# A change to a kernel

A Trainium2 kernel in raw Bass. Each change is traced through the code before it is run; then its result is given, and at the end why.

## The inputs

From the reference program:

~~~python
kernel_name = 'mk_xattn_ffn_d4_seqx_r8_915dc6'
~~~

The reference program's inputs, by name, type and shape:

~~~text
x: float32 [16, 128, 256]
ctx_2048: float32 [16, 128, 256]
mask_Bx1x2048_fk1: float32 [16, 1, 256]
L0_xattn_encoding: float32 [2, 1, 1, 256, 8]
L0_xattn_Wq: float32 [128, 128]
L0_xattn_bq: float32 [128]
L0_xattn_Wk: float32 [128, 128]
L0_xattn_bk: float32 [128]
L0_xattn_Wv: float32 [128, 128]
L0_xattn_bv: float32 [128]
L0_xattn_Wm: float32 [128, 128]
L0_xattn_bm: float32 [128]
L0_ffn_gate_w: float32 [32, 256]
L0_ffn_w1: float32 [32, 256, 176]
L0_ffn_w2: float32 [32, 176, 256]
L0_ffn_w3: float32 [32, 256, 176]
L0_ffn_sw1: float32 [256, 352]
L0_ffn_sw2: float32 [352, 256]
L0_ffn_sw3: float32 [256, 352]
L1_xattn_ln_w: float32 [256]
L1_xattn_ln_b: float32 [256]
L1_xattn_wq: float32 [2048, 256]
L1_xattn_wq_scale: float32 []
L1_xattn_q_in_scale: float32 [256]
L1_xattn_wqx: float32 [2048, 256]
L1_xattn_wqx_scale: float32 []
L1_xattn_qx_in_scale: float32 [256]
L1_xattn_wk: float32 [1024, 256]
L1_xattn_wk_scale: float32 []
L1_xattn_k_in_scale: float32 [256]
L1_xattn_wv: float32 [1024, 256]
L1_xattn_wv_scale: float32 []
L1_xattn_v_in_scale: float32 [256]
L1_xattn_w_kv_x: float32 [2048, 256]
L1_xattn_qln_w: float32 [128]
L1_xattn_qln_b: float32 [128]
L1_xattn_kln_w: float32 [128]
L1_xattn_kln_b: float32 [128]
L1_xattn_qxln_w: float32 [128]
L1_xattn_qxln_b: float32 [128]
L1_xattn_kxln_w: float32 [128]
L1_xattn_kxln_b: float32 [128]
L1_xattn_wproj: float32 [256, 4096]
L1_xattn_proj_w_scale: float32 []
L1_xattn_proj_in_scale: float32 []
L1_xattn_proj_smooth: float32 [4096]
L1_ffn_Wr: float32 [256, 8]
L1_ffn_Wg: float32 [8, 256, 256]
L1_ffn_Wu: float32 [8, 256, 256]
L1_ffn_Wd: float32 [8, 256, 256]
L2_ffn_w_gate: float32 [1024, 256]
L2_ffn_w_up: float32 [1024, 256]
L2_ffn_w_down: float32 [256, 1024]
L2_ffn_ln_weight: float32 [1024]
L3_xattn_Wq: float32 [128, 128]
L3_xattn_bq: float32 [128]
L3_xattn_Wk: float32 [128, 128]
L3_xattn_bk: float32 [128]
L3_xattn_Wv: float32 [128, 128]
L3_xattn_bv: float32 [128]
L3_ffn_w1: float32 [682, 256]
L3_ffn_w3: float32 [682, 256]
L3_ffn_w2: float32 [256, 682]
~~~

## The kernel

This version passes the check below. Parts that the changes do not touch are left out, as marked.

~~~python
from contextlib import ExitStack
import numpy as np
import concourse.bass as bass
from concourse import mybir
F32 = mybir.dt.float32
BF16 = mybir.dt.bfloat16
U16 = mybir.dt.uint16
U32 = mybir.dt.uint32
ALU = mybir.AluOpType
ACT = mybir.ActivationFunctionType
AX = mybir.AxisListType
P = 128
B = 16
D = 256
DC = D // P
BANK = 512
EPS = 1e-5
# ... lines 18 to 20 left out
N_EXP, TOP_K, CAP, INTER = 32, 6, 256, 176
SLOTS = N_EXP * CAP
# ... lines 23 to 28 left out
class Count:
    def __init__(self, sem, base, unit):
        self.sem, self.base, self.unit = sem, base, unit
    def at(self, n):
        return self.base + n * self.unit
class Signals:
    def __init__(self, nc, ctx):
        self.nc, self.ctx, self.shared, self.ends = nc, ctx, {}, {}
        self.taken = {}
    def begin(self):
        self.taken = {}
    def new(self, name):
        sem = self.ctx.enter_context(self.nc.semaphore(name))
        self.ends[sem] = 0
        return sem
    def claim(self, name, n, unit=1, own=False):
        if own:
            sem = self.new(name)
        else:
            words = name.split("_")
            kind = words[1] if words[1] in ("d", "p", "v", "a", "g") else words[0]
            pool, at = self.shared.setdefault(kind, []), self.taken.get(kind, 0)
            if at == len(pool):
                pool.append(self.new(f"{name}_{len(pool)}"))
            sem = pool[at]
            self.taken[kind] = at + 1
        c = Count(sem, self.ends[sem], unit)
        self.ends[sem] += n * unit
        return c
class Chain:
    def __init__(self, engine, sem):
        self.engine, self.sem, self.n = engine, sem, 0
    def mark(self, instruction):
        instruction.then_inc(self.sem, 1)
        self.n += 1
        return self.n
    def after(self, n=None):
        self.engine.wait_ge(self.sem, self.n if n is None else n)
class Core:
    def __init__(self, nc, ctx, A, out):
        self.nc, self.ctx, self.A, self.out = nc, ctx, A, out
        self.sig = Signals(nc, ctx)
        self.bank = [ctx.enter_context(nc.psum_tensor(f"bank{i}", [P, BANK], F32)) for i in range(8)]
        self.X = self.sb("X", [P, B, D])
# ... lines 73 to 85 left out
        self.stages = 0
        sem = lambda n: self.sig.claim(n, 0, own=True).sem
# ... lines 88 to 90 left out
    def sb(self, name, shape, dt=F32, ctx=None):
        return (ctx or self.ctx).enter_context(self.nc.sbuf_tensor(name, shape, dt))
# ... lines 93 to 106 left out
class Load(Stage):
    def __init__(self, k, whole=False):
        self.k, self.whole = k, whole
# ... lines 110 to 133 left out
class Store(Stage):
    def __init__(self, k):
        self.k = k
# ... lines 137 to 147 left out
    for hd in (8, 16):
# ... lines 149 to 161 left out
class TernaryWeights:
    PIECE = 768
    def __init__(self, k, names, width, count, least):
        self.k, self.names, self.width, self.count, self.least = k, names, width, count, least
        self.pieces = [(i, min(self.PIECE, width - i)) for i in range(0, width, self.PIECE)]
    def allocate(self, ctx):
        s = lambda name, shape, dt=F32: self.k.sb(f"{self.names[0]}_{name}", shape, dt, ctx)
        self.w = s("wf", [P, 3, self.width])
        self.w16 = s("w16", [P, 3, self.width], BF16)
        self.sums_, self.sum, self.m, self.inv = s("sums", [P, 3, len(self.pieces)]), s("sum", [P, 3]), s("m", [P, 3]), s("inv", [P, 3])
    def signals(self):
        claim = self.k.sig.claim
        self.d_w = claim("t_d_w", 3, 16)
        self.v_sum = claim("t_v_sum", 1)
        self.v_w16 = claim("t_v_w16", 1)
# ... lines 177 to 179 left out
    def sums(self, v):
# ... lines 181 to 188 left out
        v.tensor_reduce(self.sum[:, :], self.sums_[:, :, :], AX.X, ALU.add).then_inc(self.v_sum.sem, 1)
    def total(self, t, ps):
        t.wait_ge(self.v_sum.sem, self.v_sum.at(1))
# ... lines 192 to 212 left out
                    c.mark(x)
                yield
# ... lines 215 to 222 stand in the diff
        self.NS = self.heads // self.J
        self.ROWS, self.MROWS = 6 * hd, 9 * (layer == 3)
        self.scale = float(hd) ** -0.5
        self.NH = B * self.heads
        self.NST = 3 if layer != 2 else 6
        self.NV = 5 if layer != 2 else 9
        self.NB = 2 if layer != 2 else 4
        self.ctx = ExitStack()
        self.order()
# ... lines 232 to 268 left out
    def allocate(self):
        k, layer, heads = self.k, self.layer, self.heads
# ... lines 271 to 276 left out
        self.V1 = s("V1", [P, self.NV, 2, heads, 32])
# ... lines 278 to 285 left out
        self.cut = k.nc.dram_tensor(f"cut_{layer}", (B, 2, P, 6, D), BF16, kind="Internal").ap()
        self.o_out = k.nc.dram_tensor(f"o_{layer}", (B, heads, 32, D), F32, kind="Internal").ap()
        self.r_out = k.nc.dram_tensor(f"r_{layer}", (B, heads, D), F32, kind="Internal").ap()
# ... lines 289 to 301 left out
    def signals(self):
        claim, NH, layer = self.k.sig.claim, self.NH, self.layer
# ... lines 304 to 312 left out
        self.d_row = [claim(f"a_d_row{i}", NH // 16 * self.J, 16) for i in range(2)]
# ... lines 314 to 319 left out
        self.g_V = claim("a_g_V", 2 * self.NV)
# ... lines 321 to 330 left out
    def loads(self, b):
        i, J = b % self.NST, self.J
        loads = []
        for w, stack in enumerate((self.stack_q, self.stack_k)):
            rows = self.cut[b, w].rearrange("(s j d) c n -> j (d c) s n", j=J, d=self.hd)
# ... lines 336 to 342 left out
    def rows(self, h, more=0):
# ... lines 344 to 346 left out
        A, layer = self.k.A, self.layer
# ... lines 348 to 388 left out
    def rows_of_ones(self, sp):
        sp.wait_ge(self.v_one.sem, self.v_one.at(1))
        for i in range(self.NST):
            for j in range(self.J):
                row = 64 * j + self.ROWS + self.MROWS
                sp.dma_start(self.stack_k[row:row + self.NX, i, :, :],
                             self.one16[:, :].unsqueeze(1).to_broadcast([self.NX, self.NS, D])).then_inc(self.d_one.sem, 16)
    def load_ctx(self, sp, b):
# ... lines 397 to 403 left out
        sp.dma_start(dst, self.k.A["ctx"][:, b, :]).then_inc(self.d_ctx[i].sem, 16)
    def store_cut(self, sp, b):
# ... lines 406 to 409 left out
        sp.dma_start(self.cut[b, 0, :, 0:3, :], q[:, 0:1, :].to_broadcast([P, 3, D])).then_inc(d.sem, 16)
        sp.dma_start(self.cut[b, 1, :, 0:3, :], kk[:, :, :]).then_inc(d.sem, 16)
        sp.dma_start(self.cut[b, 0, :, 3:5, :], q[:, 1:2, :].to_broadcast([P, 2, D])).then_inc(d.sem, 16)
# ... lines 413 to 426 left out
    def load_share(self, sp, b):
# ... lines 428 to 431 left out
        rows = self.o_out[b][:, self.hd, :].rearrange("h (c w) -> h c w", c=P // self.heads)
        sp.dma_start(self.share[:, i, :], rows).then_inc(self.d_share[i].sem, 16)
# ... lines 434 to 437 left out
    def load_O(self, sp, b):
# ... lines 439 to 442 left out
        sp.dma_start(self.num[:, i, :], self.o_out[b][:, 0:self.hd, :]).then_inc(self.d_or[i].sem, 16)
        sp.dma_start(self.den[:, i, :], self.r_out[b].unsqueeze(1).to_broadcast([self.heads, self.hd, D])).then_inc(self.d_or[i].sem, 16)
# ... lines 445 to 456 left out
    def scores(self, t, h, w):
# ... lines 458 to 465 left out
        if second:
# ... lines 467 to 469 left out
            if w % 8 == 0:
                t.wait_ge(self.d_row[g % 2].sem, self.d_row[g % 2].at((g // 2 + 1) * self.J))
            if w >= 3:
                t.wait_ge(self.a_exp.sem, self.a_exp.at(w - 2))
        for n in range(2):
            if first:
                rows, slot = self.rows(h)
# ... lines 477 to 481 left out
            if second:
                rows, slot = self.rows(w, self.NX)
# ... lines 484 to 512 left out
    def side_matmuls(self, t, what, at):
        k, layer, i = self.k, self.layer, at % self.NB
        ps = self.side_bank(t, (what, at))
        if what == "T":
            self.ternary.total(t, ps).then_inc(self.p_m.sem, 1)
# ... lines 518 to 543 left out
    def dve(self, v):
# ... lines 545 to 547 left out
        for t in self.steps():
# ... lines 549 to 556 left out
            if t == 61 and self.ternary:
                self.ternary.means(v, self.filled(v, ("T", 0))).then_inc(self.v_m.sem, 1)
# ... lines 559 to 598 left out
        g, at = divmod(h, 8)
# ... lines 600 to 607 left out
    def side_vectors(self, v, t):
        k, layer, X, c = self.k, self.layer, self.k.X, self.k.dve
        at = self.starts(t, 0)
        if at is not None:
            gain = self.scale if layer == 2 else 1.0
# ... lines 613 to 618 stand in the diff
            c.after()
            v.tensor_scalar(m[:, 2:3], m[:, 1:2], EPS, gain ** -2, ALU.add, ALU.mult).then_inc(self.v_var.sem, 1)
        at = self.starts(t, 4)
# ... lines 622 to 627 left out
                v.wait_ge(self.p_m.sem, self.p_m.at(self.uses["X" if layer == 0 else "Q", at - self.NB] + 1))
            dst = self.QK[:, i, 0, :] if layer == 2 else self.xn[:, i, :]
            v.tensor_scalar(dst, X[:, at, :], m[:, 0:1], m[:, 3:4], ALU.subtract, ALU.mult).then_inc(self.v_x.sem, 1)
        for w, what, after in ((1, "C", 7), (0, "X", 10)):
# ... lines 632 to 640 left out
        at = self.starts(t, 9)
# ... lines 642 to 648 left out
        at = self.ended(t, self.VALUES + 14)
# ... lines 650 to 659 left out
        at = self.ended(t, self.SUM)
# ... lines 661 to 669 left out
        at = self.ended(t, self.SUM + 3)
# ... lines 671 to 694 left out
        for side, rows in enumerate(([(0, 0), (0, 0), (0, 0), (1, 0), (1, 0), (2, 0), None, None, None],
                                     [(0, 1), (1, 1), (2, 1), (0, 1), (1, 1), (0, 1), (0, 2), (1, 2), (2, 2)])):
# ... lines 697 to 704 left out
    def copy_maxima(self, a, g):
        a.wait_ge(self.p_m.sem, self.p_m.at(self.uses["N", g] + 1))
        if g >= 2:
            a.wait_ge(self.d_row[g % 2].sem, self.d_row[g % 2].at(g // 2 * self.J))
        a.copy(self.nm_T[:, g % 2, :], self.k.bank[7][0:8 * self.NX, 0:P].bitcast(BF16)).then_inc(self.a_nm.sem, 1)
    def store_maxima(self, a, g):
        b, first = divmod(8 * g, self.heads)
# ... lines 712 to 716 left out
        for j in range(self.J):
            row = 64 * j + self.ROWS + self.MROWS
            a.dma_start(self.stack_q[row:row + self.NX, b % self.NST, slots, :],
                        self.nm_T[j * n * self.NX:(j + 1) * n * self.NX, g % 2, :]).then_inc(self.d_row[g % 2].sem, 16)
# ... lines 721 to 728 stand in the diff
            a.copy(self.V1[:, i, :, :, 0:self.hd], ps[:, 0:D].rearrange("p (n h d) -> p n h d", n=2, h=self.heads)).then_inc(self.a_V.sem, 1)
            return
        for n in range(2):
            x = a.activation(self.V1[:, i, n, :, 0:self.hd], ps[:, n * P:(n + 1) * P].rearrange("p (h d) -> p h d", h=self.heads),
# ... lines 733 to 742 left out
    def first_part(self, a, b):
# ... lines 744 to 751 left out
        if b >= self.NB:
            a.wait_ge(self.d_cut[i].sem, self.d_cut[i].at(5 * (b // self.NB)))
# ... lines 754 to 764 stand in the diff
            at = self.starts(t, 0)
            if at is not None:
# ... lines 767 to 772 stand in the diff
                    g.wait_ge(self.v_m.sem, self.v_m.at(self.by_dve[what, at] + 1))
                    x, y = self.QK[:, at % self.NB, w, :], self.t1[:, at % self.NB, w, :]
# ... lines 775 to 785 left out
            at = self.ended(t, self.SUM + 2)
# ... lines 787 to 792 stand in the diff
        part = [self.nm_part[:, i, :, :, j, :] for j in range(self.NX)]
# ... lines 794 to 803 left out
class Combine:
    def __init__(self, k):
        self.k = k
    def allocate(self, ctx):
        self.slot = self.k.sb("slot", [P, B, TOP_K], U32, ctx)
        self.wts = self.k.sb("wts", [P, B, 8], F32, ctx)
    def signals(self):
        claim = self.k.sig.claim
        self.d_row = [claim(f"c_d_row{j}", B, 16, own=True) for j in range(TOP_K)]
        self.v_add = claim("c_v_add", B * TOP_K, own=True)
    def gather(self, g, rows, b, j):
        if b:
            g.wait_ge(self.v_add.sem, self.v_add.at(TOP_K * (b - 1) + j + 1))
        at = bass.IndirectOffsetOnAxis(ap=self.slot[:, b, j:j + 1], axis=0)
        g.indirect_dma_start(rows[:, j, :], None, self.k.obuf, at, bounds_check=SLOTS, oob_is_err=False).then_inc(self.d_row[j].sem, 16)
    def add(self, v, rows, b, j):
        X = self.k.X
        v.wait_ge(self.d_row[j].sem, self.d_row[j].at(b + 1))
        if j:
            v.wait_ge(self.v_add.sem, self.v_add.at(TOP_K * b + j))
        v.scalar_tensor_tensor(X[:, b, :], rows[:, j, :], self.wts[:, b, j:j + 1], X[:, b, :], ALU.mult, ALU.add).then_inc(self.v_add.sem, 1)
class Fp8Weights:
# ... lines 826 to 829 left out
    def __init__(self, k):
        self.k = k
        self.cuts = [(j, c_, col) for j, (name, at, width) in enumerate(self.PARTS)
                     for c_ in range(DC) for col in range(at, at + width, self.STG)]
    def allocate(self, ctx):
        s = lambda name, shape, dt=F32: self.k.sb(f"f_{name}", shape, dt, ctx)
        self.lnwb = s("lnwb", [P, 2, D])
        self.ins, self.rins = s("ins", [P, 4, DC]), s("rins", [P, 4, DC])
        self.hln = s("hln", [P, 8])
        self.ws, self.ws2, self.wins = s("ws", [P, 6]), s("ws2", [P, 6]), s("wins", [P, 4, DC])
        self.smooth, self.rsmooth = s("smooth", [P, 2 * HEADS1]), s("rsmooth", [P, 2 * HEADS1])
        self.w3 = s("w3", [P, 3, DC, self.NW], BF16)
        self.wkv, self.wmean = s("wkv", [P, DC, 2 * self.NK]), s("wmean", [P, DC, GROUPS1])
    def allocate_staging(self, ctx):
        s = lambda name, n: self.k.sb(f"f_{name}", [P, n, self.STG], F32, ctx)
        self.stage, self.rest = s("stage", 2), s("rest", 3)
        self.mean = self.k.sb("f_mean", [P, 2, self.STG // HD1], F32, ctx)
    def signals(self):
        claim, n = self.k.sig.claim, len(self.cuts)
        self.d_par, self.v_par = claim("f_d_par", 6, 16), claim("f_v_par", 1)
        self.d_kv = claim("f_d_kv", 1, 16)
        self.d_st = [claim(f"f_d_st{i}", n // 2, 16) for i in range(2)]
        self.a_scaled, self.v_centred, self.a_w0, self.v_rest, self.a_w1, self.v_w2 = (
            claim(f"f_{x}", n) for x in ("a_scaled", "v_centred", "a_w0", "v_rest", "a_w1", "v_w2"))
    def load_parameters(self, sp):
        A = self.k.A
# ... lines 856 to 859 left out
    def load(self, sp, n):
# ... lines 861 to 863 left out
        sp.dma_start(self.stage[:, n % 2, :], self.k.A["w_in"][:, c_, col:col + self.STG]).then_inc(self.d_st[n % 2].sem, 16)
# ... lines 865 to 881 left out
        for at in (0, 4):
# ... lines 883 to 895 left out
        a.activation(x, x, ACT.Copy, scale=self.wins[:, j, c_:c_ + 1]).then_inc(self.a_scaled.sem, 1)
# ... lines 897 to 925 left out
TILES = SLOTS // P
class MoeTop6(Stage):
    NG = 4
# ... lines 929 to 935 left out
    def __init__(self, k, combine, fp8):
        self.k, self.combine, self.fp8 = k, combine, fp8
        self.ctx = ExitStack()
    def allocate(self):
        k, NG = self.k, self.NG
# ... lines 941 to 944 left out
        with ExitStack() as c:
            s = lambda name, shape, dt=F32: k.sb(f"m_{name}", shape, dt, c)
# ... lines 947 to 950 left out
            self.ex, self.total = s("ex", [P, NG, N_EXP]), s("total", [P, N_EXP])
# ... lines 952 to 958 stand in the diff
            self.keep, self.where = s("keep", [P, NG, N_EXP]), s("where", [P, NG, N_EXP])
            self.slotf = s("slotf", [P, B, TOP_K])
# ... lines 961 to 963 left out
        with ExitStack() as c:
            s = lambda name, shape, dt=F32: k.sb(f"m_{name}", shape, dt, c)
# ... lines 966 to 969 left out
        self.rows_out = k.obuf[0:SLOTS, :].rearrange("(e s p) d -> e p s d", e=N_EXP, p=P)
        self.signals()
    def signals(self):
        claim, G = self.k.sig.claim, self.GROUPS
# ... lines 974 to 976 left out
        self.v_hot, self.p_who, self.v_who, self.v_token = claim("m_v_hot", G), claim("m_p_who", G + 1), claim("m_v_who", G), claim("m_v_token", 1)
# ... lines 978 to 987 left out
        self.d_oe = [claim(f"m_d_oe{r}", E // 2, 16) for r in range(2)]
# ... lines 989 to 993 left out
    def sp(self, sp):
        A = self.k.A
# ... lines 996 to 999 left out
        sp.dma_start(self.count[:, :], A["c_count"]).then_inc(self.d_par.sem, 16)
        sp.dma_start(self.lane[:, :], A["c_lane"]).then_inc(self.d_par.sem, 16)
# ... lines 1002 to 1096 left out
    def tokens(self, t, g):
        ps = self.k.bank[0]
        t.wait_ge(self.v_hot.sem, self.v_hot.at(g + 1))
# ... lines 1100 to 1160 left out
        for ps, at, w, done in ((pa[:, 0:CAP], 0, P, None), (pa[0:self.W13 - 2 * P, CAP:2 * CAP], 2 * P, self.W13 - 2 * P, self.p_ea),
                                (pb[:, 0:CAP], P, P, self.p_eb)):
# ... lines 1163 to 1178 left out
    def dve(self, v):
        k, c, X, G = self.k, self.k.dve, self.k.X, self.GROUPS
        for n in range(3):
            self.moments(v, n)
            if n:
                self.normalise(v, n - 1)
# ... lines 1185 to 1191 stand in the diff
        self.choose(v, 0)
        self.slots(v, 0)
# ... lines 1194 to 1241 left out
        at = slice(bs[0], bs[-1] + 1)
# ... lines 1243 to 1248 left out
    def spread(self, a, n):
        return a.unsqueeze(len(a.shape)).to_broadcast(list(a.shape) + [n])
    def weights(self, v, g):
        c, NG = self.k.dve, self.NG
# ... lines 1253 to 1258 left out
        v.tensor_tensor(e, lg, self.spread(ntop[:, sl, 0], N_EXP), ALU.subtract).then_inc(self.v_lg.sem, 1)
    def choose(self, v, g):
        c, NG = self.k.dve, self.NG
# ... lines 1262 to 1289 left out
    def slots(self, v, g):
        c, NG = self.k.dve, self.NG
        sl = slice(NG * g, NG * (g + 1))
        slot, hot = self.combine.slot, self.hot
# ... lines 1294 to 1301 left out
        c.mark(v.tensor_tensor(hot[:, :, :, :], hot[:, :, :, :], self.where[:, :, :].unsqueeze(2).to_broadcast([P, NG, TOP_K, N_EXP]),
                               ALU.mult))
        c.after()
        c.mark(v.tensor_reduce(self.slotf[:, sl, :], hot[:, :, :, :], AX.X, ALU.add))
        c.after()
        v.tensor_scalar(slot[:, sl, :], self.slotf[:, sl, :], float(SLOTS), None, ALU.add).then_inc(self.v_slot.sem, 1)
    def places(self, v, g):
# ... lines 1309 to 1314 stand in the diff
        c.mark(v.tensor_scalar(self.cut[:, 0, :, :], slot, 7, None, ALU.logical_shift_right))
        c.mark(v.tensor_scalar(self.cut[:, 1, :, :], slot, P - 1, None, ALU.bitwise_and))
# ... lines 1317 to 1334 stand in the diff
        v.wait_ge(self.p_who.sem, self.p_who.at(g + 1))
# ... lines 1336 to 1356 left out
        X, b = self.k.X, 4 * g + 2 * pair
# ... lines 1358 to 1370 left out
    def expert_copy(self, v, e):
        i = e % 2
        v.wait_ge(self.p_ed.sem, self.p_ed.at(e + 1))
        if e >= 2:
            v.wait_ge(self.d_oe[i].sem, self.d_oe[i].at(e // 2))
        v.tensor_copy(self.oe[:, i, :, :].rearrange("p s d -> p (s d)"), self.k.bank[4 + i][:, :]).then_inc(self.v_oe.sem, 1)
    def act(self, a):
# ... lines 1378 to 1404 left out
        for i in range(2):
            a.wait_ge(self.d_oe[i].sem, self.d_oe[i].at(N_EXP // 2))
# ... lines 1407 to 1433 left out
    def store(self, a, e):
        i = e % 2
        a.wait_ge(self.v_oe.sem, self.v_oe.at(e + 1))
        a.dma_start(self.rows_out[e], self.oe[:, i, :, :]).then_inc(self.d_oe[i].sem, 16)
    def pool(self, g):
# ... lines 1439 to 1445 left out
        for e in range(N_EXP):
# ... lines 1447 to 1449 left out
            for s_ in range(2):
# ... lines 1451 to 1466 stand in the diff
        self.xn, self.xnT = s("xn", [P, B, D]), s("xnT", [P, 2, DC, NG, P])
        self.wr, self.expert = s("wr", [P, DC, NE]), s("expert", [P, N_EXP])
        self.count, self.lane = s("count", [P, P]), s("lane", [P, 1])
# ... lines 1470 to 1480 stand in the diff
        self.in_tile, self.at_place = s("in_tile", [P, B, 2, 2, NT], BF16), s("at_place", [P, B, 2, P], BF16)
        self.who, self.listed, self.token = s("who", [2 * NT, P]), s("listed", [P, 2, NT]), s("token", [P, NT], U32)
        self.ownf, self.own = s("ownf", [1, NT]), s("own", [1, NT], mybir.dt.int32)
        self.stats, self.mv, self.rstd = s("stats", [P, B, 6]), s("mv", [P, B, 2]), s("rstd", [P, B])
# ... lines 1485 to 1509 stand in the diff
        sp.dma_start(self.expert[:, :], A["c_expert"]).then_inc(self.d_par.sem, 16)
        sp.dma_start(self.trif[:, :], A["c_tri"]).then_inc(self.d_par.sem, 16)
        sp.dma_start(self.count[:, :], A["c_count"]).then_inc(self.d_par.sem, 16)
        sp.dma_start(self.lane[:, :], A["c_lane"]).then_inc(self.d_par.sem, 16)
# ... lines 1514 to 1520 left out
        for j in range(self.NT):
            r = j % self.RO
            sp.wait_ge(self.v_oe.sem, self.v_oe.at(j + 1))
            sp.dma_start(self.rows_out[j * P:(j + 1) * P, :], self.oe[:, r, :]).then_inc(self.d_oe[r].sem, 16)
    def pe(self, t):
# ... lines 1526 to 1535 left out
        t.wait_ge(self.v_own.sem, self.v_own.at(1))
        own = {}
# ... lines 1538 to 1577 left out
    def totals(self, t):
        t.matmul(self.k.bank[6][:, 0:self.NE], self.ones16[:, :], self.before[:, B, :], start=True, stop=True).then_inc(self.p_all.sem, 1)
    def tokens(self, t):
        n, last = 2 * self.NT, 2 * B - 1
        t.wait_ge(self.v_hot.sem, self.v_hot.at(1))
# ... lines 1583 to 1589 left out
    def rows_T(self, t, j):
        ps = self.k.bank[j % 2]
        t.wait_ge(self.d_xe[j % self.RX].sem, self.d_xe[j % self.RX].at(j // self.RX + 1))
# ... lines 1593 to 1633 left out
    def dve(self, v):
# ... lines 1635 to 1649 left out
        for i in range(self.NT + 3):
            if 0 <= i - 1 < self.NT:
                self.product(v, i - 1)
            if i >= 3:
# ... lines 1654 to 1661 stand in the diff
        for b in bs:
            c.mark(v.bn_stats(self.stats[:, b, :], X[:, b, :]))
# ... lines 1664 to 1678 left out
        c, X = self.k.dve, self.k.X
# ... lines 1680 to 1686 left out
    def choose(self, v, g):
        c, NE, NG, top, pr = self.k.dve, self.NE, self.NG, self.top, self.pr
# ... lines 1689 to 1698 left out
        v.tensor_tensor(pr[:, 0, sl], top[:, sl, 1], top[:, sl, 0], ALU.subtract).then_inc(self.v_df.sem, 1)
# ... lines 1700 to 1723 left out
    def slots(self, v, g):
        c, NG, NE, sl = self.k.dve, self.NG, self.NE, slice(4 * g, 4 * g + 4)
# ... lines 1726 to 1730 left out
        v.tensor_copy(self.slot[:, sl, :], self.slotf[:, sl, :]).then_inc(self.v_slot.sem, 1)
# ... lines 1732 to 1738 left out
    def counting(self, *shape):
        n = self.count[:, 0:shape[-1]]
        for _ in shape[1:]:
            n = n.unsqueeze(1)
        return n.to_broadcast([P] + list(shape))
    def spread(self, a, n):
        return a.unsqueeze(len(a.shape)).to_broadcast(list(a.shape) + [n])
    def layout(self, v):
        c, NE, NT = self.k.dve, self.NE, self.NT
        n, before = self.tiles[:, 0, :], self.tiles[:, 1, :]
        v.wait_ge(self.p_all.sem, self.p_all.at(1))
        v.tensor_scalar(n, self.k.bank[6][:, 0:NE], (P - 1) / 2.0, 1.0 / P, ALU.add, ALU.mult).then_inc(self.v_all.sem, 1)
        v.wait_ge(self.v_all.sem, self.v_all.at(1))
# ... lines 1752 to 1758 left out
    def list_tokens(self, v):
        c, NT, tile = self.k.dve, self.NT, self.in_tile
# ... lines 1761 to 1770 left out
        v.tensor_scalar(tile[:, :, :, 0, :], tile[:, :, :, 0, :], self.lane[:, 0:1], None, ALU.mult).then_inc(self.v_hot.sem, 1)
        self.owners(v)
        v.wait_ge(self.p_who.sem, self.p_who.at(1))
        v.tensor_copy(self.who[:, :], self.k.bank[7][0:2 * NT, 0:P]).then_inc(self.v_who.sem, 1)
        v.wait_ge(self.p_list.sem, self.p_list.at(1))
        v.tensor_copy(self.listed[:, :, :].rearrange("p m n -> p (m n)"), self.k.bank[6][:, 0:2 * NT]).then_inc(self.v_list.sem, 1)
        v.wait_ge(self.v_list.sem, self.v_list.at(1))
        v.scalar_tensor_tensor(self.token[:, :], self.listed[:, 1, :], float(P), self.listed[:, 0, :], ALU.mult,
                               ALU.add).then_inc(self.v_token.sem, 1)
    def owners(self, v):
        c, NE, NT = self.k.dve, self.NE, self.NT
        c.mark(v.tensor_tensor(self.past[:, :, :], self.incl[0:1, 0:NE - 1].unsqueeze(1).to_broadcast([1, NT, NE - 1]),
                               self.count[0:1, 0:NT].unsqueeze(2).to_broadcast([1, NT, NE - 1]), ALU.is_le))
        c.after()
        c.mark(v.tensor_reduce(self.ownf[:, :], self.past[:, :, :], AX.X, ALU.add))
        c.after()
# ... lines 1787 to 1794 stand in the diff
        c.mark(v.reciprocal(pr[:, 2, :], pr[:, 0, :]))
        c.after()
        c.mark(v.tensor_tensor(pr[:, 3, :], pr[:, 1, :], pr[:, 2, :], ALU.mult))
# ... lines 1798 to 1807 left out
    def copy_out(self, v, j):
        r = j % self.RO
        v.wait_ge(self.p_dn.sem, self.p_dn.at(j + 1))
# ... lines 1811 to 1823 stand in the diff
                self.copy_T(a, g)
            if g >= 1:
                self.exp(a, g - 1)
        for i in range(self.NT + 2):
            if i < self.NT:
                self.copy_rows(a, i)
            if 0 <= i - 1 < self.NT:
# ... lines 1831 to 1841 left out
    def exp(self, a, g):
        sl = slice(self.NG * g, self.NG * (g + 1))
        a.wait_ge(self.v_df.sem, self.v_df.at(g + 1))
        a.activation(self.pr[:, 1, sl], self.pr[:, 0, sl], ACT.Exp).then_inc(self.a_df.sem, 1)
    def copy_rows(self, a, j):
        a.wait_ge(self.p_xT.sem, self.p_xT.at(j + 1))
        if j >= self.RT:
            a.wait_ge(self.p_up.sem, self.p_up.at(j - self.RT + 1))
        a.copy(self.xeT[:, j % self.RT, :, :].rearrange("p c t -> p (c t)"), self.k.bank[j % 2][:, 0:D]).then_inc(self.a_xT.sem, 1)
# ... lines 1851 to 1860 left out
    def pool(self, g):
# ... lines 1862 to 1867 left out
        for j in range(self.NT):
            r = j % self.RX
            if j >= self.RX:
                g.wait_ge(self.p_xT.sem, self.p_xT.at(j - self.RX + 1))
# ... lines 1872 to 1888 stand in the diff
        self.k, self.ternary = k, ternary
        self.ctx = ExitStack()
    def allocate(self):
        I = self.I
        s = lambda name, shape, dt=F32: self.k.sb(f"b_{name}", shape, dt, self.ctx)
        self.lnw = s("lnw", [P, I])
        self.wgate, self.wup = (self.ternary.w16[:, j, :].rearrange("p (c i) -> p c i", c=DC) for j in range(2))
        self.wdown = self.ternary.w16[:, 2, :].rearrange("p (c d) -> p c d", c=self.IC)
        self.stats, self.mv = s("stats", [P, B, 6]), s("mv", [P, B, 4])
        self.xn, self.xq, self.xqT = s("xn", [P, 2, D]), s("xq", [P, 2, D], BF16), s("xqT", [P, 3, D], BF16)
        self.sc = s("sc", [P, B, 12])
        self.sil, self.h, self.sq = s("sil", [P, 2, BANK]), s("h", [P, 4, I]), s("sq", [P, I])
        self.hq, self.hqT = s("hq", [P, 2, I], BF16), s("hqT", [P, 2, I], BF16)
        self.signals()
    def signals(self):
        claim = self.k.sig.claim
        self.d_par = claim("d_par", 1, 16)
        self.v_var, self.g_pow = claim("v_var", B), claim("g_rstd", B)
        self.v_rx, self.a_rx, self.v_xq, self.p_xT, self.a_xT = (claim(n, B) for n in ("b_v_rx", "b_a_rx", "b_v_xq", "p_tr", "a_T"))
        self.p_ua, self.p_ub, self.a_sil, self.v_h = (claim(n, 2 * B) for n in ("p_ua", "p_ub", "a_sg", "v_h"))
        self.a_sq, self.v_ms, self.g_ms = (claim(n, B) for n in ("b_a_sq", "b_v_ms", "b_g_ms"))
        self.v_rh, self.a_rh, self.v_hq, self.p_hT, self.a_hT = (claim(n, B) for n in ("b_v_rh", "b_a_rh", "b_v_hq", "b_p_hT", "b_a_hT"))
        self.p_dn, self.v_dn = claim("p_dn", B), claim("v_dn", B)
# ... lines 1912 to 1916 left out
    def pe(self, t):
        t.wait_ge(self.ternary.v_w16.sem, self.ternary.v_w16.at(1))
# ... lines 1919 to 1961 left out
        k, c, X, sc, wm = self.k, self.k.dve, self.k.X, self.sc, self.ternary.m
# ... lines 1963 to 2079 left out
class TernaryFfn(Stage):
    NG, HT = 4, HT3
    def __init__(self, k, ternary):
        self.k, self.ternary = k, ternary
        self.ctx = ExitStack()
    def allocate(self):
        HT = self.HT
        s = lambda name, shape, dt=F32: self.k.sb(f"t_{name}", shape, dt, self.ctx)
        w16 = self.ternary.w16
        self.w1, self.w3 = (w16[:, j, :].rearrange("p (c i) -> p c i", c=DC) for j in range(2))
        self.w2 = w16[:, 2, :].rearrange("p (c d) -> p c d", c=HT)
        self.stats, self.mv, self.rstd = s("stats", [P, B, 6]), s("mv", [P, B, 2]), s("rstd", [P, B])
        self.xn, self.xf, self.xr = s("xn", [P, B, D]), s("xf", [P, 2, DC, BANK]), s("xr", [P, DC, BANK])
        self.xs, self.gs = s("xs", [P, 2, 3, DC, BANK], BF16), s("gs", [P, 2, 3, HT, BANK], BF16)
        self.sg, self.gf, self.gr = s("sg", [P, 2, BANK]), s("gf", [P, 3, BANK]), s("gr", [P, 3, BANK])
        self.signals()
    def signals(self):
        claim, NG, HT = self.k.sig.claim, self.NG, self.HT
        self.v_var, self.g_rstd, self.v_n = claim("v_var", 1), claim("g_rstd", 1), claim("v_n", B)
        self.p_tr, self.a_T = claim("p_tr", B // 2), claim("a_T", B // 2)
        self.a_x0, self.v_x1, self.a_x1, self.v_x2 = (claim(n, NG) for n in ("t_a_x0", "t_v_x1", "t_a_x1", "t_v_x2"))
        self.p_ua, self.p_ub, self.a_sg, self.v_g = (claim(n, NG * HT) for n in ("p_ua", "p_ub", "a_sg", "v_h"))
        self.a_g0, self.v_g1, self.a_g1, self.v_g2 = (claim(n, NG * HT) for n in ("t_a_g0", "t_v_g1", "t_a_g1", "t_v_g2"))
        self.p_dn, self.v_dn = claim("p_dn", 2 * NG), claim("v_dn", 2 * NG)
# ... lines 2104 to 2107 left out
    def pe(self, t):
        self.transposes(t, 0, 0)
        self.transposes(t, 0, 1)
        t.wait_ge(self.ternary.v_w16.sem, self.ternary.v_w16.at(1))
# ... lines 2112 to 2151 left out
        c, X = self.k.dve, self.k.X
# ... lines 2153 to 2178 left out
        X, c = self.k.X, self.k.dve
# ... lines 2180 to 2211 left out
    def add(self, v, g, pair):
        X, b = self.k.X, 4 * g + 2 * pair
        x = X[:, b:b + 2, :].rearrange("p b d -> p (b d)")
        v.wait_ge(self.p_dn.sem, self.p_dn.at(2 * g + pair + 1))
        v.scalar_tensor_tensor(x, self.k.bank[4 + pair][:, :], self.ternary.m[:, 2:3], x, ALU.mult, ALU.add).then_inc(self.v_dn.sem, 1)
# ... lines 2217 to 2268 left out
class Fp8Attention(Stage):
# ... lines 2270 to 2279 left out
    def __init__(self, k, combine, fp8):
        self.k, self.combine, self.fp8 = k, combine, fp8
        self.ctx = ExitStack()
# ... lines 2283 to 2305 left out
    def kind(item):
# ... lines 2307 to 2321 left out
    def allocate(self):
# ... lines 2323 to 2333 left out
        self.rows = s("rows", [P, TOP_K, D])
# ... lines 2335 to 2338 left out
    def signals(self):
        claim, NU = self.k.sig.claim, self.NU
        count = {c: sum(self.kind(x) == c for x in self.items) for c in "NVO"}
        self.d_pj = claim("f_d_pj", 8, 16, own=True)
        self.d_ctx = [claim(f"a_d_ctx{i}", B // 2, 16) for i in range(2)]
        self.v_eps = claim("f_v_eps", 1)
        self.v_var, self.g_rstd, self.v_n = claim("v_var", 2 * B), claim("g_rstd", 2 * B), claim("v_n", B)
        self.v_zm, self.g_z, self.v_z = (claim(f"f_{n}", B) for n in ("v_zm", "g_z", "v_z"))
        self.p_turn, self.a_turn = claim("p_tr", len(self.turn_of)), claim("a_T", len(self.turn_of))
        self.p_pj = claim("p_ua", len(self.items))
        self.a_sq, self.v_hv, self.v_hn = claim("a_sg", count["N"]), claim("f_v_hv", count["N"]), claim("f_v_hn", count["N"])
        self.g_hr, self.a_V, self.v_out = claim("f_g_hr", count["N"]), claim("f_a_V", count["V"]), claim("v_dn", count["O"])
        self.p_S, self.v_max, self.a_exp, self.v_rs, self.g_P, self.p_o, self.a_cb, self.v_cm, self.g_c, self.v_cb = (
            claim(n, NU) for n in ("a_p_S", "a_v_max", "a_a_exp", "f_v_rs", "f_g_P", "a_p_O", "f_a_cb", "f_v_cm", "f_g_c", "f_v_cb"))
# ... lines 2353 to 2416 left out
        t.wait_ge(self.a_turn.sem, self.a_turn.at(self.turn_of["P", u] + 1))
# ... lines 2418 to 2562 left out
    def scale_heads(self, v, item):
# ... lines 2564 to 2570 left out
        v.tensor_tensor(by_head(self.raw[:, r, :]), by_head(self.bank_of[item][:, :]),
                        self.factors(item).unsqueeze(2).to_broadcast([P, self.HPB, HD1]), ALU.mult).then_inc(self.v_hn.sem, 1)
# ... lines 2573 to 2593 left out
        at = lambda x: x.rearrange("p (r n) -> p r n", r=3)
        v.tensor_tensor(at(self.cb[:, u % self.NCB, :]), at(self.cf[:, :]), steps, ALU.subtract).then_inc(self.v_cb.sem, 1)
    def add(self, v, item):
        X, b, n = self.k.X, item[0], self.by_kind[item]
        v.wait_ge(self.p_pj.sem, self.p_pj.at(self.index[item] + 1))
        if item[2]:
            v.wait_ge(self.v_out.sem, self.v_out.at(n))
        v.scalar_tensor_tensor(X[:, b, :], self.bank_of[item][:, 0:D], self.fp8.ws2[:, 5:6], X[:, b, :],
                               ALU.mult, ALU.add).then_inc(self.v_out.sem, 1)
# ... lines 2603 to 2640 left out
            a.wait_ge(self.p_turn.sem, self.p_turn.at(self.turn_of["P", u - 3] + 1))
# ... lines 2642 to 2718 left out
    def round_z(self, g, b):
        zb, zm, zq = self.z_flat(b)
        g.wait_ge(self.v_zm.sem, self.v_zm.at(b + 1))
        if b + 1 < B:
            g.wait_ge(self.combine.v_add.sem, self.combine.v_add.at(TOP_K * (b + 1) + 4))
# ... lines 2724 to 2730 left out
    def divide(self, g, u):
        pm = self.Pm[:, u % 3, :].rearrange("p (h t) -> p h t", h=self.HPB)
        g.wait_ge(self.v_rs.sem, self.v_rs.at(u + 1))
        g.tensor_tensor(pm, pm, self.rs[:, u % 3, :].unsqueeze(2).to_broadcast([P, self.HPB, P]), ALU.mult).then_inc(self.g_P.sem, 1)
# ... lines 2735 to 2738 left out
def program(nc, A, out, stages=range(8)):
    with ExitStack() as ctx:
        k = Core(nc, ctx, A, out)
        plan = [Load(k, 0 not in stages)]
        l2 = TernaryWeights(k, ("w_gate", "w_up", "w_down"), DC * I2, D * I2, EPS)
        l3 = TernaryWeights(k, ("w1_L3", "w3_L3", "w2_L3"), DC * HT3 * P, D * HID3, 0.0)
        def stage(s):
            k.sig.begin()
            s.allocate()
            s.ctx.close()
            plan.append(s)
        if 0 in stages:
            stage(Attention(k, 0, None))
        if 1 in stages:
            with ExitStack() as memory:
                combine, fp8 = Combine(k), Fp8Weights(k)
                combine.allocate(memory)
# ... lines 2756 to 2767 stand in the diff
                l3.allocate(memory)
                stage(Attention(k, 3, l3))
                stage(TernaryFfn(k, l3))
# ... lines 2771 to 2802 left out
def arrays_of(inp):
    a = {k: np.asarray(v) for k, v in inp.items()}
    rows = lambda x: np.ascontiguousarray(np.transpose(x, (1, 0, 2)))
# ... lines 2806 to 2868 left out
~~~

## The check

Each version is built for the chip and then run in the instruction-level simulator with its race detector on. The run must end, and the outputs must be finite and agree with the reference within bounds. A version can fail by a data race, a semaphore race, a deadlock, NaN or inf, wrong values, a read of memory that it has not written, or a refusal by the build. The simulator fills memory that was never written with NaN and refuses most reads of bytes that still belong to an earlier tile. The race detector takes semaphore waits and drains, with what follows from them, as order. Queue order serves between TensorE's matmuls and transposes, except in the row-tile case below; on another engine it does not order a compute instruction's write after an earlier compute instruction's read, whatever the distance. It also counts as data races, when nothing orders them, two engines on one PSUM bank and 32-partition quadrant, reads included; two matmuls from different row tiles of one tiling mode into one bank and quadrant; and two Pool instructions in which different Q7 cores both read or both write the same 16 partitions, the cores being counted from each operand's start partition. A wait on an engine's compute instruction covers its earlier compute instructions. Most reads of SBUF or PSUM bytes last written under another tensor's name are refused, padding included.

## Change 1, to the kernel above

~~~diff
--- before.py
+++ after.py
@@ -215,8 +215,8 @@
 class Attention(Stage):
     NX = 3
     LEAD, TURNED, EXP, VALUES, SUM = 40, 21, 22, 24, 53
-    def __init__(self, k, layer, ternary):
-        self.k, self.layer, self.ternary = k, layer, ternary
+    def __init__(self, k, layer, ternary, pairs=None):
+        self.k, self.layer, self.ternary, self.pairs = k, layer, ternary, pairs
         self.hd = hd = 16 if layer == 2 else 8
         self.heads = P // hd
         self.J = 2 if hd == 8 else 1
@@ -613,6 +613,8 @@
             st, m = self.stats[:, at, :], self.mv[:, at, :]
             if layer == 0 and at % 4 == 0:
                 v.wait_ge(k.d_x[at // 4].sem, k.d_x[at // 4].at(1))
+            if self.pairs:
+                self.pairs.add(v, at)
             c.mark(v.bn_stats(st, X[:, at, :]))
             c.after()
             c.mark(v.bn_aggr(m[:, 0:2], st))
@@ -721,8 +723,8 @@
     def copy_V(self, a, b):
         i, ps = b % self.NV, self.k.bank[7]
         a.wait_ge(self.p_m.sem, self.p_m.at(self.uses["V", b] + 1))
-        if b == 0:
-            a.wait_ge(self.g_V.sem, self.g_V.at(2 * self.NV))
+        if b < self.NV:
+            a.wait_ge(self.g_V.sem, self.g_V.at(2 * b + 2))
         if b >= self.NV:
             a.wait_ge(self.p_O.sem, self.p_O.at((b - self.NV + 1) * self.heads // 4))
         if self.layer != 3:
@@ -754,11 +756,10 @@
         a.copy(self.parts[:, i, :, 0, :], self.QK[:, i, :, :]).then_inc(self.a_p0.sem, 1)
     def pool(self, g):
         k, layer, c = self.k, self.layer, self.k.pool
-        for i in range(self.NV):
-            g.memset(self.V1[:, i, :, :, :], 0.0).then_inc(self.g_V.sem, 1)
-            g.wait_ge(self.g_V.sem, self.g_V.at(2 * i + 1))
-            g.memset(self.V1[:, i, :, :, self.hd:self.hd + 1], 1.0).then_inc(self.g_V.sem, 1)
         g.wait_ge(k.v_const.sem, k.v_const.at(3))
+        if self.pairs:
+            self.pairs.gather(g, 0)
+            self.pairs.gather(g, 1)
         for t in self.steps():
             if self.eighth(t, 1) is not None:
                 self.cut_maxima(g, self.eighth(t, 1))
@@ -767,6 +768,10 @@
                 m = self.mv[:, at, :]
                 g.wait_ge(self.v_var.sem, self.v_var.at(at + 1))
                 g.tensor_tensor(m[:, 3:4], m[:, 2:3], k.half_pow[:, 0:1], ALU.pow).then_inc(self.g_pow.sem, 1)
+                if at < self.NV:
+                    self.clear_V(g, at)
+                if self.pairs and at + 2 < B:
+                    self.pairs.gather(g, at + 2)
             for w, what, after in ((1, "C", 8), (0, "X", 11)):
                 at = self.starts(t, after)
                 if at is not None and layer == 0:
@@ -787,6 +792,10 @@
             if at is not None and layer != 0:
                 g.wait_ge(self.v_on.sem, self.v_on.at(at + 1))
                 g.tensor_tensor(k.X[:, at, :], k.X[:, at, :], self.On[:, at % self.NB, :], ALU.add).then_inc(self.g_X.sem, 1)
+    def clear_V(self, g, i):
+        g.memset(self.V1[:, i, :, :, :], 0.0).then_inc(self.g_V.sem, 1)
+        g.wait_ge(self.g_V.sem, self.g_V.at(2 * i + 1))
+        g.memset(self.V1[:, i, :, :, self.hd:self.hd + 1], 1.0).then_inc(self.g_V.sem, 1)
     def cut_maxima(self, g, n):
         i, c = n % 2, self.k.pool
         nm, rest = self.nm[:, i], self.nm_rest[:, :, :, :]
@@ -952,7 +961,7 @@
             self.topi, self.topf, self.ntop = s("topi", [P, B, 8], U32), s("topf", [P, B, 8]), s("ntop", [P, B, 2])
             self.hot = s("hot", [P, NG, TOP_K, N_EXP])
             self.hit = s("hit", [P, self.GROUPS + 1, 1 + NG, N_EXP], BF16)
-            self.count, self.count16, self.lane = s("count", [P, P]), s("count16", [P, P], BF16), s("lane", [P, 1])
+            self.count, self.lane = s("count", [P, P]), s("lane", [P, 1])
             self.cut, self.cutf = s("cut", [P, 2, NG, TOP_K], U32), s("cutf", [P, 2, NG, TOP_K])
             self.in_tile, self.at_place = s("in_tile", [P, NG, TOP_K, 2, TILES], BF16), s("at_place", [P, NG, TOP_K, P], BF16)
             self.who = s("who", [P, P])
@@ -1185,7 +1194,6 @@
         self.normalise(v, 2)
         v.wait_ge(self.d_par.sem, self.d_par.at(6))
         c.mark(v.tensor_copy(self.tri[:, :], self.trif[:, :]))
-        c.mark(v.tensor_copy(self.count16[:, :], self.count[:, :]))
         c.mark(v.memset(self.hit[:, 0, 0, :], 0.0))
         v.tensor_copy(self.ones16[:, :], k.ones[:, :]).then_inc(self.v_one.sem, 1)
         self.weights(v, 0)
@@ -1309,6 +1317,7 @@
         c, NG = self.k.dve, self.NG
         sl = slice(NG * g, NG * (g + 1))
         slot, tile = self.combine.slot[:, sl, :], self.in_tile
+        counting = lambda n: self.count[:, 0:n].unsqueeze(1).unsqueeze(1).to_broadcast([P, NG, TOP_K, n])
         v.wait_ge(self.v_slot.sem, self.v_slot.at(g + 1))
         if g:
             v.wait_ge(self.p_who.sem, self.p_who.at(g))
@@ -1317,18 +1326,13 @@
         c.after()
         c.mark(v.tensor_copy(self.cutf[:, :, :, :], self.cut[:, :, :, :]))
         c.after()
-        c.mark(v.tensor_tensor(tile[:, :, :, 0, :], self.count[:, 0:TILES].unsqueeze(1).unsqueeze(1).to_broadcast([P, NG, TOP_K, TILES]), self.spread(self.cutf[:, 0, :, :], TILES), ALU.is_equal))
+        c.mark(v.tensor_tensor(tile[:, :, :, 0, :], counting(TILES), self.spread(self.cutf[:, 0, :, :], TILES), ALU.is_equal))
         c.after()
         for i in range(NG):
             c.mark(v.tensor_scalar(tile[:, i, :, 1, :], tile[:, i, :, 0, :], float(NG * g + i), None, ALU.mult))
         c.after()
         c.mark(v.tensor_scalar(tile[:, :, :, 0, :], tile[:, :, :, 0, :], self.lane[:, 0:1], None, ALU.mult))
-        for n in range(NG * TOP_K):
-            i, j = divmod(n, TOP_K)
-            x = v.tensor_scalar(self.at_place[:, i, j, :], self.count16[:, :], self.cutf[:, 1, i, j:j + 1], None, ALU.is_equal)
-            if n < NG * TOP_K - 1:
-                c.mark(x)
-        x.then_inc(self.v_hot.sem, 1)
+        v.tensor_tensor(self.at_place[:, :, :, :], counting(P), self.spread(self.cutf[:, 1, :, :], P), ALU.is_equal).then_inc(self.v_hot.sem, 1)
         c.after()
     def gather_tokens(self, v, g):
         ps = self.k.bank[0][:, 0:P]
@@ -1451,16 +1455,48 @@
                 at = bass.IndirectOffsetOnAxis(ap=self.token[:, 2 * e + s_:2 * e + s_ + 1], axis=0)
                 g.indirect_dma_start(self.xe[:, r, s_, :], None, self.k.xbuf, at, bounds_check=B * P - 1,
                                      oob_is_err=False).then_inc(self.d_xe[r].sem, 16)
+class Pairs:
+    RO, RR = 4, 4
+    def __init__(self, k):
+        self.k = k
+        self.rows_out = k.nc.dram_tensor("top2_out", (MoeTop2.NT * P, D), F32, kind="Internal").ap()
+    def allocate(self, ctx):
+        s = lambda name, shape, dt=F32: self.k.sb(f"pair_{name}", shape, dt, ctx)
+        self.place, self.pr, self.rows = s("place", [P, B, 2], U32), s("pr", [P, 4, B]), s("rows", [P, self.RR, 2, D])
+    def signals(self):
+        claim, NT = self.k.sig.claim, MoeTop2.NT
+        self.n_oe = [-(-(NT - i) // self.RO) for i in range(self.RO)]
+        self.d_oe = [claim(f"pair_d_oe{i}", self.n_oe[i], 16, own=True) for i in range(self.RO)]
+        self.d_row = [claim(f"pair_d_row{i}", B // self.RR * 2, 16, own=True) for i in range(self.RR)]
+        self.v_sum = claim("pair_v_sum", B, own=True)
+    def gather(self, g, b):
+        r = b % self.RR
+        if b == 0:
+            for i in range(self.RO):
+                g.wait_ge(self.d_oe[i].sem, self.d_oe[i].at(self.n_oe[i]))
+        if b >= self.RR:
+            g.wait_ge(self.v_sum.sem, self.v_sum.at(b - self.RR + 1))
+        for j in range(2):
+            at = bass.IndirectOffsetOnAxis(ap=self.place[:, b, j:j + 1], axis=0)
+            g.indirect_dma_start(self.rows[:, r, j, :], None, self.rows_out, at, bounds_check=MoeTop2.NT * P - 1,
+                                 oob_is_err=False).then_inc(self.d_row[r].sem, 16)
+    def add(self, v, b):
+        X, c, r = self.k.X, self.k.dve, b % self.RR
+        v.wait_ge(self.d_row[r].sem, self.d_row[r].at(2 * (b // self.RR + 1)))
+        c.mark(v.scalar_tensor_tensor(X[:, b, :], self.rows[:, r, 0, :], self.pr[:, 2, b:b + 1], X[:, b, :], ALU.mult, ALU.add))
+        c.after()
+        v.scalar_tensor_tensor(X[:, b, :], self.rows[:, r, 1, :], self.pr[:, 3, b:b + 1], X[:, b, :],
+                               ALU.mult, ALU.add).then_inc(self.v_sum.sem, 1)
+        v.wait_ge(self.v_sum.sem, self.v_sum.at(b + 1))
 class MoeTop2(Stage):
     NE, HC, LIMIT, NG = 8, 2, 7.0, 4
     GROUPS = B // NG
     NT = (2 * B * P + NE * (P - 1)) // P
-    RX, RT, RO, RR = 6, 3, 4, 4
-    def __init__(self, k):
-        self.k = k
+    RX, RT, RO = 6, 3, Pairs.RO
+    def __init__(self, k, pairs):
+        self.k, self.pairs, self.rows_out = k, pairs, pairs.rows_out
         self.ctx = ExitStack()
         self.rows_in = k.xbuf.rearrange("(b p) d -> p b d", p=P)
-        self.rows_out = k.nc.dram_tensor("top2_out", (self.NT * P, D), F32, kind="Internal").ap()
     def allocate(self):
         NE, NG, HC, NT = self.NE, self.NG, self.HC, self.NT
         s = lambda name, shape, dt=F32: self.k.sb(f"n_{name}", shape, dt, self.ctx)
@@ -1470,11 +1506,11 @@
         self.trif, self.tri, self.ones16 = s("trif", [P, P]), s("tri", [P, P], BF16), s("ones16", [P, P], BF16)
         self.lg = s("lg", [P, 2, NG, NE])
         self.top, self.topi, self.topf = s("top", [P, B, 8]), s("topi", [P, B, 8], U32), s("topf", [P, B, 8])
-        self.pr = s("pr", [P, 4, B])
+        self.pr = self.pairs.pr
         self.hot, self.hotw = s("hot", [P, B, 2, NE]), s("hotw", [P, B, 2, NE])
         self.hit, self.before = s("hit", [P, B, NE], BF16), s("before", [P, B + 1, NE], BF16)
         self.where = s("where", [P, NG, NE])
-        self.slotf, self.slot, self.place = s("slotf", [P, B, 2]), s("slot", [P, B, 2], U32), s("place", [P, B, 2], U32)
+        self.slotf, self.slot = s("slotf", [P, B, 2]), s("slot", [P, B, 2], U32)
         self.cut, self.cutf = s("cut", [P, 2, B, 2], U32), s("cutf", [P, 2, B, 2])
         self.upto, self.tiles, self.incl = s("upto", [P, NE, NE]), s("tiles", [P, 2, NE]), s("incl", [P, NE])
         self.past = s("past", [1, NT, NE - 1])
@@ -1485,25 +1521,24 @@
         self.wgu, self.wd = s("wgu", [P, NE, DC, 2 * D]), s("wd", [P, NE, HC, D])
         self.xe, self.xeT = s("xe", [P, self.RX, D]), s("xeT", [P, self.RT, DC, P])
         self.sg, self.h, self.hT = s("sg", [P, 2, D]), s("h", [P, 2, D]), s("hT", [P, 2, HC, P])
-        self.oe, self.rows = s("oe", [P, self.RO, D]), s("rows", [P, self.RR, 2, D])
+        self.oe = s("oe", [P, self.RO, D])
         self.signals()
     def signals(self):
         claim, G, NT = self.k.sig.claim, self.GROUPS, self.NT
         self.d_par, self.d_w = claim("d_par", 5, 16), claim("n_d_w", 2 * self.NE, 16)
         self.d_rows = claim("n_d_rows", G, 16)
         self.d_xe = [claim(f"n_d_xe{i}", -(-(NT - i) // self.RX), 16, own=True) for i in range(self.RX)]
-        self.d_oe = [claim(f"n_d_oe{i}", -(-(NT - i) // self.RO), 16) for i in range(self.RO)]
-        self.d_row = [claim(f"n_d_row{i}", B // self.RR * 2, 16, own=True) for i in range(self.RR)]
+        self.pairs.signals()
+        self.d_oe = self.pairs.d_oe
         self.v_one, self.v_var, self.g_rstd, self.v_n = claim("n_v_one", 1), claim("v_var", G), claim("g_rstd", G), claim("v_n", G)
         self.p_tr, self.a_T = claim("p_tr", 2 * G), claim("a_T", 2 * G)
         self.p_lg, self.v_lg, self.v_df, self.a_df, self.v_hit, self.p_cnt, self.v_cnt, self.v_slot = (
             claim(n, G) for n in ("p_lg", "v_lg", "n_v_df", "n_a_df", "n_v_hit", "n_p_cnt", "n_v_cnt", "n_v_slot"))
-        self.p_all, self.v_all, self.v_own, self.v_place = (claim(n, 1) for n in ("n_p_all", "n_v_all", "n_v_own", "n_v_place"))
+        self.p_all, self.v_all, self.v_own = (claim(n, 1) for n in ("n_p_all", "n_v_all", "n_v_own"))
         self.v_hot, self.p_who, self.v_who, self.p_list, self.v_list, self.v_token = (
             claim(n, 1) for n in ("n_v_hot", "n_p_who", "n_v_who", "n_p_list", "n_v_list", "n_v_token"))
         self.p_xT, self.a_xT, self.p_up, self.a_sg, self.v_h, self.p_hT, self.a_hT, self.p_dn, self.v_oe = (
             claim(n, NT) for n in ("n_p_xT", "n_a_xT", "p_ua", "a_sg", "v_h", "n_p_hT", "n_a_hT", "p_dn", "n_v_oe"))
-        self.v_sum = claim("n_v_sum", B)
     def sp(self, sp):
         A = self.k.A
         sp.dma_start(self.wr[:, :, :], A["Wr"]).then_inc(self.d_par.sem, 16)
@@ -1654,8 +1689,6 @@
                 self.copy_out(v, i - 3)
             if i == 1:
                 self.places(v)
-        for b in range(B):
-            self.add(v, b)
     def moments(self, v, g):
         c, X = self.k.dve, self.k.X
         bs, sl = range(4 * g, 4 * g + 4), slice(4 * g, 4 * g + 4)
@@ -1787,8 +1820,7 @@
         v.tensor_copy(self.own[:, :], self.ownf[:, :]).then_inc(self.v_own.sem, 1)
     def places(self, v):
         c, pr = self.k.dve, self.pr
-        v.scalar_tensor_tensor(self.place[:, :, :], self.cutf[:, 0, :, :], float(P), self.cutf[:, 1, :, :], ALU.mult,
-                               ALU.add).then_inc(self.v_place.sem, 1)
+        c.mark(v.scalar_tensor_tensor(self.pairs.place[:, :, :], self.cutf[:, 0, :, :], float(P), self.cutf[:, 1, :, :], ALU.mult, ALU.add))
         v.wait_ge(self.a_df.sem, self.a_df.at(self.GROUPS))
         c.mark(v.tensor_scalar(pr[:, 0, :], pr[:, 1, :], 1.0, None, ALU.add))
         c.after()
@@ -1811,13 +1843,6 @@
         if j >= self.RO:
             v.wait_ge(self.d_oe[r].sem, self.d_oe[r].at(j // self.RO))
         v.tensor_copy(self.oe[:, r, :], self.k.bank[6 + j % 2][:, 0:D]).then_inc(self.v_oe.sem, 1)
-    def add(self, v, b):
-        X, c, r = self.k.X, self.k.dve, b % self.RR
-        v.wait_ge(self.d_row[r].sem, self.d_row[r].at(2 * (b // self.RR + 1)))
-        c.mark(v.scalar_tensor_tensor(X[:, b, :], self.rows[:, r, 0, :], self.pr[:, 2, b:b + 1], X[:, b, :], ALU.mult, ALU.add))
-        c.after()
-        v.scalar_tensor_tensor(X[:, b, :], self.rows[:, r, 1, :], self.pr[:, 3, b:b + 1], X[:, b, :],
-                               ALU.mult, ALU.add).then_inc(self.v_sum.sem, 1)
     def act(self, a):
         for g in range(self.GROUPS + 1):
             if g < self.GROUPS:
@@ -1872,17 +1897,6 @@
             at = bass.IndirectOffsetOnAxis(ap=self.token[:, j:j + 1], axis=0)
             g.indirect_dma_start(self.xe[:, r, :], None, self.k.xbuf, at, bounds_check=B * P - 1,
                                  oob_is_err=False).then_inc(self.d_xe[r].sem, 16)
-        g.wait_ge(self.v_place.sem, self.v_place.at(1))
-        for r in range(self.RO):
-            g.wait_ge(self.d_oe[r].sem, self.d_oe[r].at(-(-(self.NT - r) // self.RO)))
-        for b in range(B):
-            r = b % self.RR
-            if b >= self.RR:
-                g.wait_ge(self.v_sum.sem, self.v_sum.at(b - self.RR + 1))
-            for j in range(2):
-                at = bass.IndirectOffsetOnAxis(ap=self.place[:, b, j:j + 1], axis=0)
-                g.indirect_dma_start(self.rows[:, r, j, :], None, self.rows_out, at, bounds_check=self.NT * P - 1,
-                                     oob_is_err=False).then_inc(self.d_row[r].sem, 16)
 class Bitnet(Stage):
     I, IC = I2, I2 // P
     def __init__(self, k, ternary):
@@ -2756,12 +2770,14 @@
                 fp8.allocate(memory)
                 stage(MoeTop6(k, combine, fp8))
                 stage(Fp8Attention(k, combine, fp8))
-        if 3 in stages:
-            stage(MoeTop2(k))
-        if 4 in stages:
-            with ExitStack() as memory:
+        with ExitStack() as memory:
+            pairs = Pairs(k) if 3 in stages else None
+            if 3 in stages:
+                pairs.allocate(memory)
+                stage(MoeTop2(k, pairs))
+            if 4 in stages:
                 l2.allocate(memory)
-                stage(Attention(k, 2, l2))
+                stage(Attention(k, 2, l2, pairs))
                 stage(Bitnet(k, l2))
         if 6 in stages:
             with ExitStack() as memory:
~~~

### Trace

1. Hunks in order.
- `Attention.__init__` gains `pairs`.
- `side_vectors` calls `pairs.add(v, at)` before `bn_stats` (X, `pair_rows`, `pair_pr`).
- `copy_V` waits on `g_V` per slot for `b < self.NV`.
- `pool` loses the V1 memsets before its loop, gains gathers 0 and 1, and in the loop gains `clear_V` and `gather(at + 2)`. `clear_V` is a new method.
- MoeTop6 drops `count16` and its copy. `places` builds `at_place` with one broadcast `tensor_tensor`.
- New class `Pairs` owns `place`, `pr`, `rows`, the DRAM tensor `top2_out`, `d_oe`, `d_row` and `v_sum`.
- MoeTop2 borrows these and loses `add`, `v_place` and the final gathers with their waits.
- `program` keeps `pairs` allocated through stages 3 to 5.

2. `at_place` in MoeTop6. `counting(P)` has shape [128, 4, 6, 128]; `spread(cutf[:, 1], P)` and the destination have the same shape. Three free dimensions match the printed multiply of `hot`. Both inputs are fp32 in SBUF on all partitions, and the output is bf16 0 or 1. Places 0 to 127 are exact. `cutf` is marked and followed by `c.after()`. `count` arrives by DMA and is covered by `d_par.at(6)`. For g >= 1 the overwrite follows `p_who.at(g)`. `v_hot` still rises once per group, as its claim of G requires. The last `in_tile` operation precedes it on VectorE, so a wait on `v_hot` covers both. No printed line still uses `count16`. Closed.

3. V1 clearing. For slot i, `clear_V` raises `g_V` to 2i+1 with the zero memset, waits for that value, then raises it to 2i+2 with the ones. ACT waits `g_V.at(2 * b + 2)`: 2 for b=0, 10 for b=4, 18 for b=8 in layer 2 (NV=9). The total 18 equals the claim. At b=9 the slot is reused behind `p_O`, and column `hd` keeps its one. Could PE read V1 too soon? The V1 copy is raised in `a_V` by ACT only after the clearing, so a reader behind `a_V` inherits it. Could ACT wait for ever? The clear stands at `starts(t, 0)` behind `v_var.at(at + 1)`, while the values come later. The helper is left out, but nothing printed makes the clear depend on V. No cycle shows.

4. Gather addresses. `v_place` is gone: what orders `pair_place` before Pool's gather? `places` runs at i == 1 and `copy_out(0)` at i == 3, both on VectorE. SP stores tile j only after `v_oe.at(j + 1)`, and `gather(g, 0)` waits for every `d_oe`. A wait on `v_oe` covers the earlier VectorE write, and the store completion carries that on to Pool. `pr[:, 2]` and `pr[:, 3]` are written and read on VectorE; the chain and `v_oe` order them, and many waits lie between.

5. DRAM contents. NT = (4096 + 1016) // 128 = 39. `n_oe` is 10, 10, 10, 9, a sum of 39, equal to the stores per ring. All of `top2_out` has therefore landed before any gather reads it, which is the full-count wait that the Trainium skill's DMA page asks for between dependent DMAs.

6. Ring of gathered rows. Gathers 0 and 1 go first; at batch `at` Pool issues `at + 2`. Gather 4 is issued at batch 2 and waits `v_sum.at(1)`, which add(0) supplies. Gather 15 is issued at batch 13 and waits `v_sum.at(12)`, from add(11). Add b waits `d_row[b % 4].at(2 * (b // 4 + 1))`: 2 gathers for b=0, 4 for b=4, 8 for b=15. Both gathers of a slot are waited for together, and the slot's next pair is issued only after the previous sum, so no partial count from a later batch can satisfy the wait. Add(2) needs gather 2, issued after `v_var.at(1)`. No cycle.

7. X. Add b marks the first product, waits, does the second, waits for `v_sum.at(b + 1)`, and then `bn_stats` reads. The normalising read at `starts(t, 4)` is later. Pool's residual write at `SUM + 2` sits behind `v_on`. X[:, b] gets both terms before the layer reads it. Closed.

8. Removed waits. Stage 3 formerly ended with Pool waiting for all `d_oe`; now those waits stand at the start of Attention's `pool`. Can another engine overwrite the freed `oe` while SP's last stores still read it? `oe` (4096 bytes) is the last allocation of MoeTop2. VectorE's work after add(0) is behind `d_row`, hence behind all `d_oe`; Pool's memsets also come after. Exposed are only early writes, such as `rows_of_ones` into `stack_k` or weight loads, if they fall on those bytes. The allocation lines and the barrier between stages are left out, so an overlap is not shown. MoeTop6's ACT also waits for its stores at its end, which leaves open what the barrier covers. This stays a risk.

9. Space and names. `pairs` adds 128 + 256 + 8192 = 8576 bytes beside l2 and Attention 2; the total cannot be formed. In stage 3 the same bytes only change owner. `pair_place`, `pair_pr` and `pair_rows` are written under their own names and are not freed between. The allocation nests as a stack: pairs, stage, then l2. Semaphores: `d_oe` and `v_sum` become own, five at most beyond before; the total is not printed. Own ones cannot be claimed again by the next `begin()`, which stage 4's late waits need.

10. Weighing. Counts, ring distances and the transitive order all agree. The riskiest new access is the gather of `top2_out` through `pair_place` in the next stage, closed by `g.wait_ge(self.d_oe[i].sem, self.d_oe[i].at(self.n_oe[i]))`. What remains is the in-flight read of `oe` across the stage boundary (a possible race), then space. Neither is shown by printed lines, so a pass is the forecast.

Verdict before the run: it passes the check (chance of passing: 62 in 100).

### Result

The version failed with a data race.

~~~text
RaceCondition: Single-core race (core 0)
WRITE(a2_stack_k) without proper synchronization with prior op READ(n_oe) that updates pair_d_oe0 to 160, but this WRITE only waited on pair_d_oe0 >= 144. Both are SDMA packets (numbered per (queue, engine) ring, over the whole run, in the order their producers registered them): prior is packets on HWDGE queue of SP (qSPDynamicHW) engines 0,1,2,3,4,5,6,7,8,9,10,11,12,13,14,15 (#463 on engine 0); current is packets on HWDGE queue of SP (qSPDynamicHW) engines 0,1,2 (#473 on engine 0): the two DMAs spray these bytes over their engines differently (or the simulator does not know which engine moves [cut]
Prior Instruction I-801 :  SP DMACopy wait:S[f_v_centred_15]>=49 out=[dt.float32@top2_out_set+1179648:[[256, 128], [1, 256]]] in=[dt.float32@n_oe_set:[[1024, 128], [1, 256]]] queue=qSPDynamicHW mode=Copy oob_is_err=True cce_op=AluOpType.bypass single_packet=False ant_dge_precooked=True  update:S[pair_d_oe0]+=16
Current Instruction I-816 :  SP DMACopy out=[dt.bfloat16@a2_stack_k_set+1185792:[[12288, 3], [256, 8], [1, 256]]] in=[dt.bfloat16@a2_one16_set:[[256, 3], [0, 8], [1, 256]]] queue=qSPDynamicHW mode=Copy oob_is_err=True cce_op=AluOpType.bypass single_packet=False ant_dge_precooked=False  update:S[a_d_one_3]+=16
~~~

## Trying a fix

Step 8 already names this hazard: the in-flight `oe` read across the stage boundary. The prior READ(n_oe) is SP's store of tile 36, the tenth on ring 0, raising `pair_d_oe0` to 160; the `a2_stack_k` WRITE carries only `copy_out`'s 144. Full counts must precede the next stage on SP and VectorE.

~~~diff
--- before.py
+++ after.py
@@ -1558,4 +1558,6 @@
             sp.wait_ge(self.v_oe.sem, self.v_oe.at(j + 1))
             sp.dma_start(self.rows_out[j * P:(j + 1) * P, :], self.oe[:, r, :]).then_inc(self.d_oe[r].sem, 16)
+        for r in range(self.RO):
+            sp.wait_ge(self.d_oe[r].sem, self.d_oe[r].at(self.pairs.n_oe[r]))
     def pe(self, t):
         t.wait_ge(self.d_par.sem, self.d_par.at(5))
@@ -1690,4 +1692,6 @@
             if i == 1:
                 self.places(v)
+        for r in range(self.RO):
+            v.wait_ge(self.d_oe[r].sem, self.d_oe[r].at(self.pairs.n_oe[r]))
     def moments(self, v, g):
         c, X = self.k.dve, self.k.X
~~~

SP cannot issue `rows_of_ones` before all 39 stores have read `oe`, and VectorE regains at its stage end the cover that the removed adds gave. ScalarE likely inherits it through the stage barrier or through VectorE. The waits follow every `copy_out` and store, so no cycle arises, and no claim or byte is added. The first race may still hide another, for instance in Attention's altered V1 clearing. Chance of passing: 83 in 100.

The patched version passed the check.

The pass confirms that the stage boundary lacked the full counts; the patched version was not run on a chip. The patch cures the fault: SP itself waits before `rows_of_ones`. "Full counts must precede the next stage on SP and VectorE" is too strong: SP's wait alone orders I-816. The VectorE hunk, untested alone, may be spare. ScalarE's cover rested on left-out lines.

## Why change 1 failed

Before an SBUF buffer is reused, every DMA that reads it must have completed, unless the later write is itself a DMA whose packets follow those reads on the same rings. Here they do not, and the Trainium skill's DMA page orders nothing across the 16 engines. Before the change, `self.add(v, b)` waited on `d_row`, whose gathers followed every `d_oe`; VectorE's next-stage `v_one` likely carried that to SP.

A chip could be harmed. The ones go to partitions 96 to 98 on engines 0 to 2; by that page's swizzle, engine 8 handles those partitions in the store. Ones could enter a stored tile; not run.

The trace in hindsight. Step 8 asked the right question and named `rows_of_ones` into `stack_k`, then set it aside: "an overlap is not shown", and later "This stays a risk." It never computed what VectorE still knew at the end of stage 3. `copy_out` gives it: the last waits are 8 for ring 3 and 9 for rings 0, 1 and 2, against totals of 9 and 10. The final store of every ring was uncovered.

It also left open whether a stage barrier might help. `s.ctx.close()` directly follows `s.allocate()`, and no printed line of `rows_of_ones` waits for anything but `v_one`. MoeTop6's `a.wait_ge(self.d_oe[i].sem, self.d_oe[i].at(N_EXP // 2))` suggests that the issuing engine drains its own stores at the end of a stage, which is what the patched version adds on SP.

Step 10 then ranked the gather of `top2_out` as the riskiest access and forecast a pass, although the removed waits had lost a second duty. Step 9's "pairs, stage, then l2" holds only as a sequence, not as a nest: MoeTop2's buffers are freed before `l2` is allocated. The counts of steps 5 and 6 hold.

To carry over. When a change removes a stage's final DMA-completion waits or moves them into the next stage, compute for each engine the last count it has waited for or inherits through other waits, and check every early write there that may reuse the freed source buffer of those DMAs.
